# A change to a kernel

A Trainium2 kernel in Tile for eight cores. Each change is traced through the code before it is run; then its result is given, and at the end why.

## The inputs

From the reference program:

~~~python
kernel_name = 'mk_adj_resnorm_d4_adj_r2_f6f165'
~~~

The reference program's inputs, by name, type and shape, before any split over the cores:

~~~text
x: bfloat16 [4096, 128]
adj: bfloat16 [4096, 4096]
L0_gnn_W1: bfloat16 [128, 128]
L0_gnn_f1: bfloat16 [4096]
L0_gnn_W2: bfloat16 [128, 128]
L0_gnn_f2: bfloat16 [4096]
L1_gnn_beta: bfloat16 [1]
L2_gnn_W_msg: bfloat16 [128, 128]
L2_gnn_b_msg: bfloat16 [128]
L2_gnn_W_ih: bfloat16 [384, 128]
L2_gnn_W_hh: bfloat16 [384, 128]
L2_gnn_b_ih: bfloat16 [384]
L2_gnn_b_hh: bfloat16 [384]
L3_gnn_W_self: bfloat16 [128, 128]
L3_gnn_W_neigh: bfloat16 [128, 128]
~~~

## The kernel

This version passes the check below. Parts that the changes do not touch are left out, as marked.

~~~python
import concourse.bass as bass
from concourse import mybir
from concourse.replica_groups import CoreAddress, get_dma_mask_from_physical, logical_to_physical_core_id
F32 = mybir.dt.float32
BF16 = mybir.dt.bfloat16
ALU = mybir.AluOpType
ACT = mybir.ActivationFunctionType
ENG = mybir.EngineType
ROWS = ("core_a", "core_b", "hbm")
GROUP = [list(range(8))]
EPS = 1e-5
EPS_N = 1e-7 * EPS / (128.0 + 1e-7)
CHUNKS = ((0, 1), (1, 1), (2, 2))
OUTS = ((0, 2), (2, 1), (3, 1))
def input_shard_spec():
    return {
        "adj": (ROWS, None),
        "L0_gnn_f1": (ROWS,),
        "L0_gnn_f2": (ROWS,),
    }
def kernel(tc, ins, outs):
    nc = tc.nc
    x, adj, out = ins["x"], ins["adj"], outs[0]
    V, S, T, G = nc.vector, nc.scalar, nc.tensor, nc.gpsimd
# ... lines 25 to 28 left out
    ):
        ones = const.tile([128, 128], BF16, name="ones")
        V.memset(ones[:], 1.0)
        ident = const.tile([128, 128], BF16, name="ident")
        G.affine_select(out=ident[:], in_=ones[:], compare_op=ALU.is_equal, fill=0.0, base=0,
                        pattern=[[-1, 128]], channel_multiplier=1)
        epsc = const.tile([128, 1], F32, name="epsc")
        V.memset(epsc[:], EPS)
        mhalf = const.tile([128, 4], F32, name="mhalf")
        V.memset(mhalf[:], -0.5)
        adjn = const.tile([128, 8, 4, 512], BF16, name="adjn")
        xall = const.tile([128, 8, 4, 128], BF16, name="xall")
# ... lines 41 to 43 left out
        def load_w(eng, *ks):
            for k in ks:
                w[k] = const.tile([128, 128], BF16, name=k)
                eng.dma_start(out=w[k][:], in_=ins[k][:, :])
        f1 = const.tile([128, 4], BF16, name="f1")
        def load_adj(r, a=0, b=4):
            nc.sync.dma_start(out=adjn[:, r, a:b, :], in_=adjv[:, r, a:b, :])
        def load_x(r):
            nc.sync.dma_start(out=xall[:, r, :, :], in_=xv[:, r, :, :])
# ... lines 53 to 63 left out
        f2 = const.tile([128, 4], BF16, name="f2")
        nc.sync.dma_start(out=f2[:], in_=ins["L0_gnn_f2"][:].rearrange("(p t) -> p t", t=4))
        beta = const.tile([128, 1], BF16, name="beta")
        nc.sync.dma_start(out=beta[:], in_=ins["L1_gnn_beta"][:].unsqueeze(0).to_broadcast([128, 1]))
        for k in ("L2_gnn_W_ih", "L2_gnn_W_hh"):
            w[k] = const.tile([128, 3, 128], BF16, name=k)
# ... lines 70 to 72 left out
        xloc = const.tile([128, 4, 128], BF16, name="xloc")
        nc.sync.dma_start(out=xloc[:], in_=x[bass.ds(pid * 512, 512), :].rearrange("(p t) d -> p t d", t=4))
        bmsg = const.tile([128, 1], BF16, name="bmsg")
        nc.sync.dma_start(out=bmsg[:], in_=ins["L2_gnn_b_msg"][:].rearrange("(p o) -> p o", o=1))
        bih = const.tile([128, 3], BF16, name="bih")
        nc.sync.dma_start(out=bih[:], in_=ins["L2_gnn_b_ih"][:].rearrange("(g p) -> p g", p=128))
        bhh = const.tile([128, 3], BF16, name="bhh")
        nc.sync.dma_start(out=bhh[:], in_=ins["L2_gnn_b_hh"][:].rearrange("(g p) -> p g", p=128))
        brow = const.tile([128, 384], BF16, name="brow")
# ... lines 82 to 84 left out
        AT = const.tile([128, 8, 4, 512], BF16, name="AT")
        ET = const.tile([128, 8, 4, 512], BF16, name="ET")
        sets = []
        for k in range(3):
            sets.append([const.tile([128, 8, n * 130], BF16, name="g%d_%d" % (k, c)) for c, (_, n) in enumerate(CHUNKS)])
        names = {"s1": 0, "xw2": 1, "s2": 0, "xn": 1, "x1": 2, "x2": 0, "x3": 1, "fin": 2}
        wid = {n: (130 if n in ("x1", "xw2") else 128) for n in names}
        chs = {n: (OUTS if n == "fin" else CHUNKS) for n in names}
        gfull = {n: [sets[s][c] for c in range(3)] for n, s in names.items()}
        gat = {n: [gfull[n][c][:, :, 0:chs[n][c][1] * wid[n]] for c in range(3)] for n in names if n != "fin"}
        mine = {n: [const.tile([128, chs[n][c][1], wid[n]], BF16, name="m_%s%d" % (n, c)) for c in range(3)] for n in names}
        for n in ("s2", "x2", "x3"):
            mine[n] = [mine[n][c][:] for c in range(2)] + [mine[n][2][:, k:k + 1, :] for k in range(2)]
            gat[n] = gat[n][:2] + [gfull[n][2][:, :, k * 128:(k + 1) * 128] for k in range(2)]
        gfull["fin"] = [sets[2][2], sets[0][2], sets[0][2]]
        gat["fin"] = [sets[2][2][:, :, 0:256], sets[0][2][:, :, 0:128], sets[0][2][:, :, 128:256]]
        fin_sems = [4 * list(names).index("fin") + c for c in range(3)]
        for c in range(3):
            V.memset(mine["x1"][c][:, :, 128:130], 1.0)
            V.memset(mine["xw2"][c][:, :, 128:130], 1.0)
        cc_cm = tc.collective(replica_groups=GROUP, shared_outs=[g[:] for s in sets for g in s], sems=4 * len(names))
        cc = cc_cm.__enter__()
        order = list(names)
        def gather(n, c):
            sem = cc.sems[order.index(n) * 4 + c]
            inc = cc.remote_dma_broadcast_einops(gat[n][c], mine[n][c][:, :, :].rearrange("p t d -> p (t d)"),
                                                 remote_sem=sem, repeat="R p f -> S p R f")
            cc.wait_inc(sem, inc, acquire=[gat[n][c]])
        def xj(n, c, r, tt):
            wd = wid[n]
            return gfull[n][c][:, r, tt * wd:(tt + 1) * wd]
        plan = []
        def at(t, fn, *a):
            plan.append((t, len(plan), fn, a))
        def chain(t, steps):
            for d, fn in steps:
                at(t, fn)
                t += d + 0.2
            return t
        def put(t, steps):
            for o, fn in steps:
                at(t + o, fn)
        def run():
            for t, _, fn, a in sorted(plan, key=lambda e: e[:2]):
                fn(*a)
        def greedy(ops):
            end, free, left = {}, {}, dict(ops)
            while left:
                cand = []
                for n, (prio, eng, dur, deps, fn) in left.items():
                    if all(d in end for d in deps if isinstance(d, tuple)):
                        s = free.get(eng, 0.0)
                        for d in deps:
                            if not isinstance(d, tuple):
                                s = max(s, d)
                            elif ops[d][1] != eng:
                                s = max(s, end[d] + 0.2)
                            elif eng != "PE":
                                s = max(s, end[d] + 0.13)
                        cand.append((round(s, 3), prio, len(cand), n))
                assert cand, [(n, [d for d in e[3] if isinstance(d, tuple) and d not in end]) for n, e in list(left.items())[:4]]
                s, _, _, n = min(cand)
                _, eng, dur, _, fn = left.pop(n)
                if fn:
                    at(s, fn)
                end[n] = s + dur
                if eng:
                    free[eng] = s + dur
            return end
        pools = {}
        def open_pool(key, **kw):
            cm = tc.psum_pool(name=key, **kw)
            pools[key] = (cm, cm.__enter__())
        def close_pool(key):
            pools.pop(key)[0].__exit__(None, None, None)
        def bank(shape, dt, name):
            return pools["pp"][1].tile(shape, dt, name=name, tag="pp")
        ms = tc.manual_schedule(engines={ENG.PE, ENG.DVE, ENG.Activation, ENG.Pool})
        ms.__enter__()
        open_pool("pp", bufs=4)
        wtmp = const.tile([128, 4], BF16, name="wtmp")
        S.activation(wtmp[:], ones[:, 0:4], ACT.Exp)
        pwarm = bank([128, 512], F32, "pwarm")
        for k in range(23):
            T.matmul(pwarm[:, 0:128], ones[:], ones[:], start=True, stop=True)
        acc1 = [accp.tile([128, n * 128], F32, name="a%d" % c, tag="a%d" % c) for c, (_, n) in enumerate(CHUNKS)]
        amx = const.tile([128, 4, 512], BF16, name="amx")
        def load_tr(r, h):
            pt = bank([128, 4, 256], BF16, "pt")
            for t in range(2):
                for q in range(4):
                    T.transpose(pt[:, q, t * 128:(t + 1) * 128], adjn[:, r, 2 * h + t, q:512:4], ident[:])
            o = AT[:, r, :, h * 256:(h + 1) * 256]
            if h == 0:
                V.tensor_copy(o, pt[:])
            else:
                S.copy(o, pt[:])
        tr7 = {}
        def tr7_t(h, g):
            tr7[h, g] = pt = bank([128, 2, 256], BF16, "pt")
            for t in range(2):
                for q in range(2):
                    T.transpose(pt[:, q, t * 128:(t + 1) * 128], adjn[:, 7, 2 * h + t, 2 * g + q:512:4], ident[:])
        def tr7_c(h, g):
            (V.tensor_copy if g else S.copy)(AT[:, 7, 2 * g:2 * g + 2, h * 256:(h + 1) * 256], tr7[h, g][:])
        def max7(h):
            V.tensor_tensor(amx[:, 2 * h:2 * h + 2, :], amx[:, 2 * h:2 * h + 2, :], adjn[:, 7, 2 * h:2 * h + 2, :], ALU.max)
        def load_max(r):
            if r == 1:
                V.tensor_tensor(amx[:], adjn[:, 0, :, :], adjn[:, 1, :, :], ALU.max)
            elif r > 1:
                V.tensor_tensor(amx[:], amx[:], adjn[:, r, :, :], ALU.max)
        def load_mm(r, gs):
            for g in gs:
                t0, nt = CHUNKS[g]
                for t in range(4):
                    T.matmul(acc1[g][:], xall[:, r, t, :], AT[:, r, t, t0 * 128:(t0 + nt) * 128],
                             start=(r == 0 and t == 0), stop=(r == 7 and t == 3))
# ... lines 203 to 210 left out
        MM = 0.066
        def proj_chain(n, wt, c, accs, relu, scale):
            t0, nt = CHUNKS[c]
            h = {}
            def a():
                h["y"] = work.tile([128, nt * 128], BF16, name="yT%d" % c)
                if relu:
                    V.tensor_scalar(h["y"][:], accs[c][:], 0.0, None, ALU.max)
                elif c < 2:
                    S.copy(h["y"][:], accs[c][:])
                else:
                    V.tensor_copy(h["y"][:], accs[c][:])
            def b():
                h["p"] = bank([128, nt, 128], F32, "ps")
                for k in range(nt):
                    T.matmul(h["p"][:, k, :], h["y"][:, k * 128:(k + 1) * 128], wt[:], start=True, stop=True)
            def d():
                if scale is None:
                    V.tensor_copy(mine[n][c][:, :, 0:128], h["p"][:])
                else:
                    V.tensor_tensor(mine[n][c][:, :, 0:128], h["p"][:],
                                    scale[:, t0:t0 + nt].unsqueeze(2).to_broadcast([128, nt, 128]), ALU.mult)
                gather(n, c)
# ... lines 234 to 252 left out
        for t, (_, fn) in zip((2.55, 3.0, 3.35), pc):
            at(T1 + t, fn)
        def stage(n, natural, T0, posts, width=128, seeded=None, gaps=(0, 0), planned=False):
            accs = {}
            gs = [(t * 128, 128) for t in range(4)] if natural else [(t0 * 128, k * 128) for t0, k in CHUNKS]
            def mm(g, c, r, tt, st, sp):
                if g not in accs:
                    accs[g] = accp.tile([128, width if natural else gs[g][1]], F32, name="a%d" % g, tag="a%d" % g)
                if seeded and st:
                    seeded(g, accs)
                a = AT[:, r, CHUNKS[c][0] + tt, gs[g][0]:gs[g][0] + gs[g][1]]
                st = st and not seeded
                if natural:
                    T.matmul(accs[g][:], a, gfull[n][c][:, r, tt * wid[n]:tt * wid[n] + width], start=st, stop=sp)
                else:
                    T.matmul(accs[g][:], xj(n, c, r, tt), a, start=st, stop=sp)
# ... lines 269 to 283 left out
        def warm(t0, t1, every, pool, tag):
            h = {}
            def go():
                if not h:
                    h["t"] = pool().tile([128, 128], F32, name="wm", tag=tag)
                T.matmul(h["t"][:], ones[:], ones[:], start=True, stop=True)
            t = t0
            while t < t1:
                at(t, go)
                t += every
        am = const.tile([128, 4], BF16, name="am")
        amrow = const.tile([128, 512], BF16, name="amrow")
        bwrow = const.tile([128, 512], BF16, name="bwrow")
        bw = const.tile([128, 4], BF16, name="bw")
        hold = {}
        def spread(key, src, dst):
            def a():
                d = work.tile([128, 4, 128], BF16, name="dg")
                V.tensor_tensor(d[:], ident[:].unsqueeze(1).to_broadcast([128, 4, 128]),
                                src[:].unsqueeze(2).to_broadcast([128, 4, 128]), ALU.mult)
                hold[key] = d
            def b():
                hold[key, 1] = bank([128, 512], F32, "pr")
                T.matmul(hold[key, 1][:], ones[:], hold[key][:].rearrange("p t d -> p (t d)"), start=True, stop=True)
            def c():
                V.tensor_copy(dst[:], hold[key, 1][:])
            return [(0.4, a), (0.5, b), (0.4, c)]
        def rm1():
            V.tensor_tensor(amx[:, :, 0:256], amx[:, :, 0:256], amx[:, :, 256:512], ALU.max)
            V.tensor_tensor(amx[:, :, 0:128], amx[:, :, 0:128], amx[:, :, 128:256], ALU.max)
            V.tensor_reduce(am[:], amx[:, :, 0:128], mybir.AxisListType.X, ALU.max)
        f2f = const.tile([128, 4], F32, name="f2f")
        def bw1():
            V.tensor_copy(f2f[:], f2[:])
            c2 = work.tile([128, 4], F32, name="c2")
            V.tensor_scalar(c2[:], am[:], 1.0, 1e9, ALU.subtract, ALU.mult)
            V.tensor_tensor(c2[:], c2[:], c2[:], ALU.mult)
            b2 = work.tile([128, 3], F32, name="b2")
            V.tensor_copy(b2[:, 0:1], beta[:])
            V.tensor_scalar(b2[:, 1:2], beta[:], b2[:, 0:1], float(2.0 ** 50), ALU.mult, ALU.mult)
            V.tensor_scalar(b2[:, 2:3], beta[:], 1.0 / (128.0 + 1e-7), None, ALU.mult)
            V.tensor_scalar(b2[0:1, 0:1], beta[0:1, :], b2[0:1, 0:1], None, ALU.mult)
            V.tensor_scalar(big[:], b2[0:1, 0:1], 2500.0, None, ALU.is_gt)
            V.tensor_scalar(bw[:], c2[:], b2[:, 1:2], b2[:, 2:3], ALU.is_lt, ALU.mult)
        big = const.tile([1, 1], mybir.dt.int32, name="big")
        def load_big():
            hold["big"] = nc.values_load(big[0:1, 0:1], engines={ENG.PE, ENG.DVE, ENG.Activation, ENG.Pool, ENG.SP}, min_val=0, max_val=1)
        difs = {}
        def f_dif(r, h, eng):
            d = work.tile([128, 2, 512], BF16, name="dif", bufs=4)
            eng.tensor_tensor(d[:], AT[:, r, 2 * h:2 * h + 2, :], amrow[:].unsqueeze(1).to_broadcast([128, 2, 512]), ALU.subtract)
            difs[r, h] = d
        def f_exp(r, h):
            S.activation(ET[:, r, 2 * h:2 * h + 2, :], difs[r, h][:], ACT.Exp, scale=1e9)
        todo = [(r, h) for h in range(2) for r in range(8)]
        def exps(t, k, eng=V):
            for q in range(k):
                if todo:
                    rh = todo.pop(0)
                    at(t, f_dif, *rh, eng)
                    t += 0.65 if eng is V else 1.9
                    at(t + 0.15, f_exp, *rh)
        wT = const.tile([128, 7, 128], BF16, name="wT")
        bmsgf = const.tile([128, 1], F32, name="bmsgf")
        bin_ = const.tile([128, 1], F32, name="bin_")
        bhn = const.tile([128, 1], F32, name="bhn")
        cen = const.tile([128, 128], BF16, name="cen")
        wsi = const.tile([128, 2, 128], BF16, name="wsi")
        wq = const.tile([128, 2, 128], BF16, name="wq")
        w3h = const.tile([128, 384], BF16, name="w3h")
        w15 = const.tile([128, 384], BF16, name="w15")
        cw = const.tile([128, 128], BF16, name="cw")
        def gc1():
            pw = bank([128, 8, 128], BF16, "pw")
            T.transpose(pw[:, 0, :], w["L2_gnn_W_msg"][:], ident[:])
            for g in range(3):
                T.transpose(pw[:, 1 + g, :], w["L2_gnn_W_ih"][:, g, :], ident[:])
                T.transpose(pw[:, 4 + g, :], w["L2_gnn_W_hh"][:, g, :], ident[:])
            hold["pw"] = pw
        def gc1v():
            V.tensor_copy(wT[:], hold["pw"][:, 0:7, :])
            V.tensor_scalar(cen[:], ident[:], 1.0 / 128.0, None, ALU.subtract)
            V.tensor_copy(wsi[:, 0, :], w["L3_gnn_W_neigh"][:])
            V.tensor_tensor(wsi[:, 1, :], w["L3_gnn_W_self"][:], ident[:], ALU.add)
        def gc2a():
            hold["pq"] = bank([128, 2, 128], F32, "pq")
            for k in range(2):
                T.matmul(hold["pq"][:, k, :], wsi[:, k, :], cen[:], start=True, stop=True)
        def gc2b():
            V.tensor_copy(wq[:], hold["pq"][:])
        def gc2():
            hold["pc"] = pc = accp.tile([128, 4, 128], F32, name="pc", tag="a2")
            T.matmul(pc[:, 0, :], cen[:], ident[:], start=True, stop=True)
            for k in range(2):
                T.matmul(pc[:, 1 + k, :], wq[:, k, :], cen[:], start=True, stop=True)
            T.matmul(pc[:, 3, :], cen[:], wT[:, 0, :], start=True, stop=True)
        def gc3(k):
            pc = hold["pc"]
            if k < 2:
                V.tensor_scalar((w3h, w15)[k][:], pc[:, 0:3, :].rearrange("p a b -> p (a b)"), (0.5, 1.5)[k], None, ALU.mult)
            else:
                V.tensor_copy(cw[:], pc[:, 3, :])
        def gc4():
            V.tensor_copy(bmsgf[:], bmsg[:])
            V.tensor_copy(bin_[:], bih[:, 2:3])
            V.tensor_scalar(bhn[:], bhh[:, 2:3], 0.5, None, ALU.mult)
        rdeg = const.tile([128, 4], F32, name="rdeg")
        T2 = T1 + 2.65
# ... lines 392 to 394 left out
        exps(T2 + 4.1, 2)
        T3 = stage("s1", False, T2, lambda c, accs: proj_chain("xw2", w["L0_gnn_W2"], c, accs, True, None))
        def post3(t, accs):
            def a():
                V.tensor_scalar(mine["s2"][t][:, 0, :], accs[t][:, 0:128], f2f[:, t:t + 1], None, ALU.mult)
                gather("s2", t)
            def b():
                V.tensor_scalar(rdeg[:, t:t + 1], accs[t][:, 128:129], 1.0, None, ALU.max)
            return [(0.3, a), (0.1, b)]
        exps(T3 + 0.5, 2, G)
# ... lines 405 to 411 left out
        at(T3 + 7.6, gc4)
        T4 = stage("xw2", True, T3, post3, width=129)
        sp_bw = [fn for _, fn in spread("bw", bw, bwrow)]
        at(T4 - 1.6, sp_bw[0])
        at(T4 + 1.0, lambda: V.reciprocal(rdeg[:], rdeg[:]))
        qT = const.tile([128, 512], BF16, name="qT")
        def bn(z, key):
            hold[key, "st"] = work.tile([128, 6], F32, name="st", bufs=6)
            V.bn_stats(hold[key, "st"][:], z)
        def aggr(key):
            hold[key] = work.tile([128, 2], F32, name="mv", bufs=8)
            V.bn_aggr(hold[key][:], hold[key, "st"][:])
        def add_eps(o, key, eps):
            V.tensor_scalar(o, hold[key][:, 1:2], float(eps), None, ALU.add)
        def pow_(key, k):
            hold[key, "rs"] = work.tile([128, k], F32, name="rs%d" % k, bufs=6)
            G.tensor_tensor(hold[key, "rs"][:], hold[key, "ve"][:], mhalf[:, 0:k], ALU.pow)
        def ve(key, k):
            hold[key, "ve"] = work.tile([128, k], F32, name="ve%d" % k, bufs=6)
        def norm(o, z, key, r):
            V.tensor_scalar(o, z, hold[key][:, 0:1], r, ALU.subtract, ALU.mult)
        ops = {}
        TAG = (1, 0, 2, 3)
        def add(t, new):
            for n, (prio, eng, d, deps, fn) in new.items():
                ops[n, t] = (prio, eng, d, [(k, t) if isinstance(k, str) else k for k in deps], fn)
        acc4 = {}
        def mm4(g, c, r):
            if g not in acc4:
                acc4[g] = accp.tile([128, 128], F32, name="s4_%d" % g, tag="a%d" % g)
                T.matmul(acc4[g][:], ident[:], xloc[:, g, :], start=True, stop=False)
            T.matmul(acc4[g][:], AT[:, r, c, g * 128:(g + 1) * 128], xj("s2", min(c, 2), r, max(c - 2, 0)), start=False, stop=(c, r) == (3, 7))
        def post4(t):
            c = min(t, 2)
            k = t - CHUNKS[c][0]
            key = ("4", t)
            sl = slice(t * 128, (t + 1) * 128)
            h = {}
            def b():
                aggr(key)
                ve(key, 1)
                add_eps(hold[key, "ve"][:], key, EPS_N)
                ve(("4x", t), 1)
                add_eps(hold[("4x", t), "ve"][:], key, EPS)
            def d():
                h["xn"] = work.tile([128, 128], BF16, name="xn")
                norm(h["xn"][:], acc4[t][:], key, hold[key, "rs"][:])
            def e():
                if t < 2:
                    h["pt"] = bank([128, 128], BF16, "ptq")[:]
                else:
                    if t == 2:
                        hold["ptq"] = accp.tile([128, 2, 128], BF16, name="ptq23", tag="a1")
                    h["pt"] = hold["ptq"][:, t - 2, :]
                T.transpose(h["pt"], h["xn"][:], ident[:])
            def f():
                V.tensor_copy(mine["xn"][c][:, k, :], h["pt"])
                if t != 2:
                    gather("xn", c)
            def g():
                V.tensor_tensor(qT[:, sl], h["pt"], bwrow[:, sl], ALU.mult)
            def i():
                norm(mine["x1"][c][:, k, 0:128], acc4[t][:], key, hold[("4x", t), "rs"][:])
                if t != 2:
                    gather("x1", c)
            p = t - 300
            return {
                "bn4": (p, "DVE", 0.2, [("mm4", t, 3, 6)], lambda: bn(acc4[t][:], key)),
                "st4": (p, "DVE", 0.41, ["bn4"], b),
                "pow4": (p, "POOL", 0.5, ["st4"], lambda: pow_(key, 1)),
                "xn": (p, "DVE", 0.32, ["pow4"], d),
                "tr4": (p, "PE", 0.07, ["xn"] + ([("x1", 1)] if t > 1 else []), e),
                "cp4": (p, "DVE", 0.13, ["tr4"], f),
                "q4": (p, "DVE", 0.13, ["cp4", ("bwc",)], g),
                "pow4x": (p + 0.5, "POOL", 0.5, ["st4", "pow4", ("pow4", (1, 1, 3, 3)[t])], lambda: pow_(("4x", t), 1)),
                "x1": (p + 0.5, "DVE", 0.32, ["pow4x"], i),
            }
        ops["bwp",] = (-310, "PE", 0.25, [T4 + 0.3], sp_bw[1])
        ops["bwc",] = (-310, "DVE", 0.6, [("bwp",)], sp_bw[2])
        ops["gc2",] = (-60, "PE", 0.27, [("x1", 2), ("sc", 2)], gc2)
        for q in range(3):
            ops["gc3", q] = (-60, "DVE", (0.47, 0.47, 0.2)[q], [("gc2",) if not q else ("gc3", q - 1)], lambda q=q: gc3(q))
        for q, (r, h2) in enumerate(todo):
            ops["dif", q] = (-150 + q, "DVE", 0.6, [T4 + 0.5], lambda r=r, h2=h2: f_dif(r, h2, V))
            ops["ex", q] = (-150 + q, "ACT", 0.95, [("dif", q)], lambda r=r, h2=h2: f_exp(r, h2))
        nex = len(todo)
        s2t = (T4 - 1.2, T4 - 0.1, T4 + 1.2, T4 + 2.2)
        for g in range(4):
            add(g, post4(g))
            for c in range(4):
                for r in range(0, 8, 2):
                    ops["mm4", g, c, r] = (g - 240, "PE", 2 * MM + (MM if (c, r) == (0, 0) else 0), [T4] + ([("mm4", g, c, r - 2)] if r else [s2t[c]] + ([("mm4", g, c - 1, 6)] if c else [])),
                                           lambda g=g, c=c, r=r: (mm4(g, c, r), mm4(g, c, r + 1)))
        for c in range(3):
            t = (0, 1, 3)[c]
            ops["axn", c] = (0, None, 1.1, [("cp4", t)], None)
            ops["ax1", c] = (0, None, 1.1, [("x1", t)], None)
        att_cm = tc.sbuf_pool(name="att", bufs=3)
        def open_att():
            close_pool("pp")
            open_pool("sps", bufs=2, reuse_waits="tile")
            pools["att"] = (att_cm, att_cm.__enter__())
        oacc = {}
        def open_o(t):
            if t < 2:
                o = accp.tile([128, 2, 129], F32, name="o01", tag="a0")
                oacc[0], oacc[1] = o[:, 0, :], o[:, 1, :]
            else:
                oacc[t] = accp.tile([128, 129], F32, name="o%d" % t, tag="a%d" % t)
        sf = const.tile([128, 512], F32, name="sf")
        mk = const.tile([128, 512], F32, name="mk")
        pb = const.tile([128, 512], BF16, name="pb")
        ptb = const.tile([128, 512], BF16, name="ptb")
        mx = const.tile([128, 8], F32, name="mx")
        fsum = const.tile([128, 129], F32, name="fsum")
        fall = const.tile([128, 4, 129], BF16, name="fall")
        G.memset(fall[:], 0.0)
        def fallback():
            fs = accp.tile([128, 512], F32, name="fs", tag="a2")
            fo = accp.tile([128, 129], F32, name="fo", tag="a3")
            big = hold["big"]
            def masked(lhs, rhs, a):
                for q in range(len(rhs)):
                    n = 512 // len(rhs)
                    T.matmul(fs[:, q * n:(q + 1) * n], lhs, rhs[q], start=True, stop=True)
                V.tensor_scalar(mk[:].rearrange("p (a b) -> p a b", a=4), a, 1.0, 1e9, ALU.subtract, ALU.mult)
                V.tensor_tensor(sf[:], fs[:], mk[:], ALU.add)
            with tc.If(big != 0):
                with tc.For_i(0, 4) as t:
                    q = qT[:, bass.ds(t * 128, 128)]
                    for k in range(8):
                        c, r = k // 2, 4 * (k % 2)
                        o = max(c - 2, 0) * 128
                        masked(q, [gfull["xn"][min(c, 2)][:, r:r + 4, o:o + 128]], adjn[:, r:r + 4, bass.ds(t, 1), c:512:4].rearrange("p a o b -> p (a o) b"))
                        V.tensor_reduce(mx[:, k:k + 1], sf[:], mybir.AxisListType.X, ALU.max)
                    V.tensor_reduce(mx[:, 0:1], mx[:], mybir.AxisListType.X, ALU.max)
                    V.tensor_scalar(mx[:, 1:2], mx[:, 0:1], -1.0, None, ALU.mult)
                    V.memset(fsum[:], 0.0)
                    for k in range(8):
                        c, r = k // 2, 4 * (k % 2)
                        o = max(c - 2, 0)
                        masked(q, [gfull["xn"][min(c, 2)][:, r:r + 4, o * 128:o * 128 + 128]], adjn[:, r:r + 4, bass.ds(t, 1), c:512:4].rearrange("p a o b -> p (a o) b"))
                        S.activation(pb[:], sf[:], ACT.Exp, bias=mx[:, 1:2])
                        for a in range(4):
                            T.matmul(fs[:, a * 128:(a + 1) * 128], pb[:, a * 128:(a + 1) * 128], ident[:], start=True, stop=True)
                        V.tensor_copy(ptb[:], fs[:])
                        for a in range(4):
                            T.matmul(fo[:], ptb[:, a * 128:(a + 1) * 128], gfull["x1"][min(c, 2)][:, r + a, o * 130:o * 130 + 129], start=a == 0, stop=a == 3)
                        V.tensor_tensor(fsum[:], fo[:], fsum[:], ALU.add)
                    V.reciprocal(mx[:, 0:1], fsum[:, 128:129])
                    V.tensor_scalar(fall[:, bass.ds(t, 1), 0:129].rearrange("p o d -> p (o d)"), fsum[:], mx[:, 0:1], None, ALU.mult)
                V.memset(ET[:], 0.0)
                V.memset(qT[:], 0.0)
                for k in Ps:
                    if k not in summed:
                        V.memset(Ps[k][:], 0.0)
                for t in range(2):
                    if t == 0:
                        T.matmul(oacc[t][:, :], ident[:], ET[:, 0, 0, 0:129], start=False, stop=True)
                    T.matmul(oacc[t][:, :], ident[:], fall[:, t, :], start=t == 0, stop=False)
        units = []
        for half in range(2):
            for c in range(2):
                for r in (0, 4):
                    units.append((half * 256, 2, [(c, r + q, 0) for q in range(4)]))
            if half == 0:
                for r in (0, 2, 4, 6):
                    units.append((0, 2, [(2, r + q // 2, q % 2) for q in range(4)]))
        for t in (2, 3):
            for r in (0, 4):
                units.append((t * 128, 1, [(2, r + q // 2, q % 2) for q in range(8)]))
        nu = len(units)
        Ps = {}
        def scores(k):
            if k == 0:
                open_att()
            i0, nt, bl = units[k]
            sp = pools["sps"][1].tile([128, len(bl), nt * 128], F32, name="sp", tag="sp")
            for q, (c, r, tt) in enumerate(bl):
                T.matmul(sp[:, q, :], xj("xn", c, r, tt), qT[:, i0:i0 + nt * 128], start=True, stop=True)
            Ps[k] = sp
        def expo(k):
            i0, nt, bl = units[k]
            e = pools["att"][1].tile([128, len(bl), nt * 128], BF16, name="e")
            S.activation(e[:], Ps[k][:], ACT.Exp)
            Ps[k] = e
        def mask(k):
            i0, nt, bl = units[k]
            e = Ps[k]
            P = pools["att"][1].tile([128, len(bl), nt * 128], BF16, name="P")
            c, r, _ = bl[0]
            if c < 2:
                V.tensor_tensor(P[:], e[:], ET[:, r:r + 4, c, i0:i0 + nt * 128], ALU.mult)
            else:
                V.tensor_tensor(P[:].rearrange("p (a b) i -> p a b i", b=2), e[:].rearrange("p (a b) i -> p a b i", b=2),
                                ET[:, r:r + len(bl) // 2, 2:4, i0:i0 + nt * 128], ALU.mult)
            Ps[k] = P
        first = [True] * 4
        summed = set()
        def pv_mm(k):
            summed.add(k)
            i0, nt, bl = units[k]
            for t in range(i0 // 128, i0 // 128 + nt):
                lastu = max(q for q in range(nu) if units[q][0] <= t * 128 < units[q][0] + units[q][1] * 128)
                o = t * 128 - i0
                if t not in oacc:
                    open_o(t)
                    if t > 1:
                        T.matmul(oacc[t][:, :], ident[:], fall[:, t, :], start=True, stop=False)
                        first[t] = False
                for q, (c, r, tt) in enumerate(bl):
                    T.matmul(oacc[t][:, :], Ps[k][:, q, o:o + 128], gfull["x1"][c][:, r, tt * 130:tt * 130 + 129],
                             start=first[t] and t != 1, stop=(k == lastu and q == len(bl) - 1 and t != 0))
                    first[t] = False
        at(T4 + 1.5, load_big)
        for k, (i0, nt, bl) in enumerate(units):
            c = bl[0][0]
            need = [("axn", c)] + [("q4", t) for t in range(i0 // 128, i0 // 128 + nt)]
            ops["sc", k] = (k - 100 if k else -250, "PE", 0.53, need + ([("exp", k - 2)] if k > 1 else []), lambda k=k: scores(k))
            ops["exp", k] = (k - 100, "ACT", 0.92, [("sc", k)] + ([("mask", k - 3)] if k > 2 else []), lambda k=k: expo(k))
            ops["mask", k] = (k - 100, "DVE", 0.6, [("exp", k)] + [("ex", q) for q in range(nex)][:nex if c == 2 or True else 0] + ([("apv", k - 3)] if k > 2 else []), lambda k=k: mask(k))
            ops["apv", k] = (k - 102.5, "PE", 0.53, [("mask", k), ("ax1", c)] + ([("gc3", 2)] if k == 8 else []), lambda k=k: pv_mm(k))
        x2T = const.tile([128, 512], BF16, name="x2T")
        def post5(t):
            ts = (t,)
            key = ("5", t)
            zs = {}
            def a(t):
                zs[t] = work.tile([128, 128], BF16, name="z5", bufs=4)
                zs[t, 1] = work.tile([128, 1], F32, name="rz", bufs=4)
                V.reciprocal(zs[t, 1][:], oacc[t][:, 128:129])
            def b(t):
                c = min(t, 2)
                V.scalar_tensor_tensor(zs[t][:], oacc[t][:, 0:128], zs[t, 1][:], mine["x1"][c][:, t - CHUNKS[c][0], 0:128], ALU.mult, ALU.add)
            def d(k):
                ve(key, 1)
                add_eps(hold[key, "ve"][:, k:k + 1], ("5", ts[k], 1), EPS)
            def e(k):
                t = ts[k]
                zs[t, 2] = work.tile([128, 128], BF16, name="x2n", bufs=3)
                norm(zs[t, 2][:], zs[t][:], ("5", t, 1), hold[key, "rs"][:, k:k + 1])
            def zt(t):
                zs[t, 3] = scratch(t, BF16, "zt")
                T.transpose(zs[t, 3][:], zs[t][:], ident[:])
            def zc(t):
                zs[t, 4] = work.tile([128, 128], BF16, name="zT", bufs=3)
                (V.tensor_copy if t < 2 else S.copy)(zs[t, 4][:], zs[t, 3][:])
            def px(t):
                zs[t, 5] = scratch(t, F32, "px")
                T.matmul(zs[t, 5][:], zs[t, 4][:], cw[:], start=True, stop=True)
            def j(t):
                V.tensor_scalar(mine["x2"][t][:, 0, :], zs[t, 5][:], hold[key, "rs"][:, ts.index(t):ts.index(t) + 1], None, ALU.mult)
                gather("x2", t)
            def xt(t):
                zs[t, 6] = scratch(t, BF16, "xt")
                T.transpose(zs[t, 6][:], zs[t, 2][:], ident[:])
            def xc(t):
                V.tensor_copy(x2T[:, t * 128:(t + 1) * 128], zs[t, 6][:])
            def stats():
                aggr(("5", t, 1))
                d(0)
            p, p2 = (t - 3, t - 2.5) if t > 1 else (t - 50, t - 50)
            c_eng, c_dur = ("ACT", 0.25) if t > 1 else ("DVE", 0.13)
            return {
                "a": (p, "DVE", 0.07, [("apv", (7, 7, 13, 15)[t])], lambda: a(t)),
                "b": (p, "DVE", 0.26, ["a"], lambda: b(t)),
                "zt": (p, "PE", 0.07, ["b"], lambda: zt(t)),
                "zc": (p, c_eng, c_dur, ["zt"], lambda: zc(t)),
                "px": (p, "PE", 0.07, ["zc"], lambda: px(t)),
                "bn": (p, "DVE", 0.2, ["b"], lambda: bn(zs[t][:], ("5", t, 1))),
                "stats": (p, "DVE", 0.33, ["bn"], stats),
                "pow5": (p, "POOL", 0.5, ["stats"], lambda: pow_(key, 1)),
                "j": (p, "DVE", 0.2, ["px", "pow5"], lambda: j(t)),
                "arr": (p, None, 1.1, ["j"], None),
                "xn5": (p2, "DVE", 0.13, ["pow5"], lambda: e(0)),
                "xt": (p2, "PE", 0.07, ["xn5", ("close",)] if t > 1 else ["xn5", "j"], lambda: xt(t)),
                "xc": (p2, "DVE", 0.13, ["xt"], lambda: xc(t)),
            }
        def scratch(t, dt, name):
            return bank([128, 128], dt, name) if t > 1 and name == "xt" else accp.tile([128, 128], dt, name="%s%d" % (name, t), tag="a%d" % TAG[t])
        def close_att():
            close_pool("sps")
            open_pool("pp", bufs=4, reuse_waits="tile")
        ops["close",] = (0, None, 0, [("exp", nu - 1)], close_att)
        hn = const.tile([128, 512], BF16, name="hn")
        def prep6(t):
            sl = slice(t * 128, (t + 1) * 128)
            h = {}
            def a():
                h["ph"] = bank([128, 128], F32, "ph")
                T.matmul(h["ph"][:], wT[:, 6, :], x2T[:, sl], start=True, stop=True)
            def b():
                S.activation(hn[:, sl], h["ph"][:], ACT.Identity, scale=0.5, bias=bhn[:])
            return {"ph": (t, "PE", 0.07, ["xc", ("close",)], a), "hn": (t, "ACT", 0.25, ["ph"], b)}
        s3 = const.tile([128, 4, 128], F32, name="s3")
        acc6 = {}
        def mm6(g, c, r):
            if g not in acc6:
                acc6[g] = accp.tile([128, 128], F32, name="s6_%d" % g, tag="a%d" % TAG[g])
            T.matmul(acc6[g][:], xj("x2", min(c, 2), r, max(c - 2, 0)), AT[:, r, c, g * 128:(g + 1) * 128], start=(c, r) == (0, 0), stop=(c, r) == (3, 7))
        def gru(t):
            sl = slice(t * 128, (t + 1) * 128)
            h = {}
            def wt(key, dt):
                h[key] = work.tile([128, 128], dt, name=key, bufs=3)
                return h[key]
            def relu():
                S.activation(wt("msg", BF16)[:], acc6[t][:], ACT.Relu, bias=bmsgf[:])
            def pre():
                h["p"] = accp.tile([128, 3, 128], F32, name="gates%d" % t, tag="a%d" % TAG[t - 1]) if 0 < t < 3 else bank([128, 3, 128], F32, "gates")
                h["z3"] = bank([128, 384], F32, "z3")
                T.matmul(h["z3"][:], x2T[:, sl], w15[:], start=True, stop=False)
                for g in range(2):
                    T.matmul(h["p"][:, g, :], wT[:, 4 + g, :], x2T[:, sl], start=(g == 0), stop=False)
                    T.matmul(h["p"][:, g, :], brow[:, g * 128:(g + 1) * 128], ones[:], start=False, stop=False)
            def rz():
                for g in range(2):
                    T.matmul(h["p"][:, g, :], wT[:, 1 + g, :], h["msg"][:], start=False, stop=(g == 1))
            def trz():
                h["trz"] = work.tile([128, 2, 128], BF16, name="trz", bufs=3)
                S.activation(h["trz"][:], h["p"][:, 0:2, :], ACT.Tanh, scale=0.5)
            def v():
                V.tensor_tensor(wt("v", BF16)[:], h["trz"][:, 0, :], hn[:, sl], ALU.mult)
            def pv():
                T.matmul(h["p"][:, 2, :], wT[:, 3, :], h["msg"][:], start=True, stop=False)
                T.matmul(h["p"][:, 2, :], ident[:], hn[:, sl], start=False, stop=False)
                T.matmul(h["p"][:, 2, :], ident[:], h["v"][:], start=False, stop=True)
            def ozg():
                G.tensor_tensor(wt("u", BF16)[:], h["trz"][:, 1, :], x2T[:, sl], ALU.mult)
                G.tensor_scalar(wt("oz", BF16)[:], h["trz"][:, 1, :], -1.0, 1.0, ALU.mult, ALU.add)
            def nt():
                S.activation(wt("nT", BF16)[:], h["p"][:, 2, :], ACT.Tanh, bias=bin_[:])
            def z3g():
                T.matmul(h["z3"][:], h["u"][:], w3h[:], start=False, stop=False)
            def et():
                V.tensor_tensor(wt("eT", BF16)[:], h["oz"][:], h["nT"][:], ALU.mult)
            def z3e():
                T.matmul(h["z3"][:], h["eT"][:], w3h[:], start=False, stop=True)
            def var():
                bn(h["z3"][:, 0:128], ("6", t))
            def var2():
                aggr(("6", t))
                ve(("6", t), 1)
                add_eps(hold[("6", t), "ve"][:], ("6", t), EPS)
            def x3():
                V.tensor_scalar(mine["x3"][t][:, 0, :], h["z3"][:, 128:256], hold[("6", t), "rs"][:], None, ALU.mult)
                gather("x3", t)
            def st():
                S.activation(s3[:, t, :], h["z3"][:, 256:384], ACT.Copy, scale=hold[("6", t), "rs"][:])
            return {
                "relu": (t, "ACT", 0.25, [("mm", t, 3, 6)], relu),
                "pre": (t, "PE", 0.46, ([("relu", t - 1)] if t else [("close",)]) + ["xc"], pre),
                "rz": (t, "PE", 0.13, ["relu", "pre"], rz),
                "trz": (t, "ACT", 0.27, ["rz"], trz),
                "v": (t, "DVE", 0.13, ["trz", "hn"], v),
                "ozg": (t, "POOL", 0.64, ["trz"], ozg),
                "pv": (t, "PE", 0.2, ["v", "trz"], pv),
                "nt": (t, "ACT", 0.25, ["pv"], nt),
                "z3g": (t, "PE", 0.2, ["ozg"], z3g),
                "et": (t, "DVE", 0.13, ["ozg", "nt"], et),
                "z3e": (t, "PE", 0.2, ["et", "z3g"], z3e),
                "var": (t, "DVE", 0.2, ["z3e"], var),
                "var2": (t, "DVE", 0.4, ["var"], var2),
                "pow": (t, "POOL", 0.5, ["var2"], lambda: pow_(("6", t), 1)),
                "x3": (t, "DVE", 0.26, ["pow"], x3),
                "st": (t, "ACT", 0.25, ["x3"], st),
            }
        for t in range(4):
            add(t, post5(t))
        for t in range(4):
            add(t, prep6(t))
            add(t, gru(t))
        for g in range(4):
            for c in range(4):
                for r in range(0, 8, 2):
                    ops["mm", g, c, r] = (g - 0.9, "PE", 2 * MM, ([("mm", g, c, r - 2)] if r else [("mm", g, c - 1, 6)] if c else [("px", g), ("xt", g), ("xc", g)] if g < 2 else [("j", g)]) + [("arr", c)],
                                          lambda g=g, c=c, r=r: (mm6(g, c, r), mm6(g, c, r + 1)))
        outv = out[:, :].rearrange("(r p t) d -> p r t d", p=128, t=4)
        acc7 = {}
        def mm7(g, c, r):
            if g not in acc7:
                acc7[g] = accp.tile([128, 128], F32, name="s7_%d" % g, tag="a%d" % TAG[g])
            T.matmul(acc7[g][:], AT[:, r, c, g * 128:(g + 1) * 128], xj("x3", min(c, 2), r, max(c - 2, 0)), start=(c, r) == (0, 0), stop=(c, r) == (3, 7))
        def post7(t):
            c = max(t - 1, 0)
            h = {}
            def a():
                h["z"] = work.tile([128, 128], F32, name="z", bufs=4)
                V.scalar_tensor_tensor(h["z"][:], acc7[t][:], rdeg[:, t:t + 1], s3[:, t, :], ALU.mult, ALU.add)
            def d():
                h["sq"] = work.tile([128, 128], F32, name="sq", bufs=2)
                ve(("7", t), 1)
                V.tensor_tensor_reduce(h["sq"][:], h["z"][:], h["z"][:], 1.0 / 128.0, EPS, ALU.mult, ALU.add, hold[("7", t), "ve"][:])
            def f():
                S.activation(mine["fin"][c][:, t - OUTS[c][0], :], h["z"][:], ACT.Copy, scale=hold[("7", t), "rs"][:])
            return {
                "z7": (t + 10, "DVE", 0.26, [("mm7", t, 3, 6), "st"], a),
                "sq7": (t + 10, "DVE", 0.26, ["z7"], d),
                "pow7": (t + 10, "POOL", 0.5, ["sq7"], lambda: pow_(("7", t), 1)),
                "fin": (t + 10, "ACT", 0.25, ["pow7"], f),
            }
        for t in range(4):
            add(t, post7(t))
            ops["arr3", t] = (0, None, 1.1, [("x3", t)], None)
        for g in range(4):
            for c in range(4):
                for r in range(0, 8, 2):
                    ops["mm7", g, c, r] = (g + 10, "PE", 2 * MM, [("mm7", g, c, r - 2)] if r else [("arr3", c), ("mm7", g, c - 1, 6) if c else ("nt", g + 1) if g < 2 else ("relu", g)],
                                           lambda g=g, c=c, r=r: (mm7(g, c, r), mm7(g, c, r + 1)))
        E6 = greedy(ops)
        FB = max(E6["sc", 5], E6["x1", 3], E6["gc3", 2]) + 0.01
        assert FB < min(E6["apv", 7], E6["apv", 8])
        at(FB, fallback)
        def send(cs):
            for arm in tc.SwitchCoreId([ENG.Pool], n=512):
                rank = arm.logical % 8
                phys = [logical_to_physical_core_id(arm.logical - rank + r, arm.node_id_4) for r in range(8)]
                masks = [get_dma_mask_from_physical(p, phys[0]) for p in phys]
                first = CoreAddress.from_physical(phys[0])
                for c in cs:
                    sem = cc.sems[fin_sems[c]]
                    cc.remote_dma(gat["fin"][c][:, rank, :], mine["fin"][c][:, :, :].rearrange("p t d -> p (t d)"), remote_sem=sem,
                                  pid=first.pnc, routing_id=first.rid, dma_engine_mask=masks[rank])
                    if rank == 0:
                        cc.wait_inc(sem, sum(m.bit_count() for m in masks), acquire=[gat["fin"][c]])
        at(max(E6["fin", 0], E6["fin", 1]) - 0.24, send, (0,))
        run()
        send((1, 2))
        with tc.If(pid == 0):
            for c in range(2):
                nc.sync.dma_start(out=outv[:, :, 2 * c:2 * c + 2, :],
                                  in_=gfull["fin"][c][:, :, 0:256].rearrange("p r (t d) -> p r t d", d=128))
        ms.__exit__(None, None, None)
        pools["att"][0].__exit__(None, None, None)
        cc_cm.__exit__(None, None, None)
        close_pool("pp")
~~~

## The check

Each version is built for the chip and then run in the instruction-level simulator with its race detector on. The run must end, and the outputs must be finite and agree with the reference within bounds. A version can fail by a data race, a semaphore race, a deadlock, NaN or inf, wrong values, a read of memory that it has not written, or a refusal by the build. The simulator fills memory that was never written with NaN and refuses most reads of bytes that still belong to an earlier tile. Tile gives a tile its slot at its first write; tiles of one tag take their slots in the order in which the code first writes them, while other ready work may be reordered; a deadlock over slots is found when the kernel is built.

## Change 1, to the kernel above

~~~diff
--- before.py
+++ after.py
@@ -93,15 +93,15 @@
         gfull = {n: [sets[s][c] for c in range(3)] for n, s in names.items()}
         gat = {n: [gfull[n][c][:, :, 0:chs[n][c][1] * wid[n]] for c in range(3)] for n in names if n != "fin"}
         mine = {n: [const.tile([128, chs[n][c][1], wid[n]], BF16, name="m_%s%d" % (n, c)) for c in range(3)] for n in names}
-        for n in ("s2", "x2", "x3"):
+        for c in range(3):
+            V.memset(mine["x1"][c][:, :, 128:130], 1.0)
+            V.memset(mine["xw2"][c][:, :, 128:130], 1.0)
+        for n in ("s2", "xn", "x1", "x2", "x3"):
             mine[n] = [mine[n][c][:] for c in range(2)] + [mine[n][2][:, k:k + 1, :] for k in range(2)]
-            gat[n] = gat[n][:2] + [gfull[n][2][:, :, k * 128:(k + 1) * 128] for k in range(2)]
+            gat[n] = gat[n][:2] + [gfull[n][2][:, :, k * wid[n]:(k + 1) * wid[n]] for k in range(2)]
         gfull["fin"] = [sets[2][2], sets[0][2], sets[0][2]]
         gat["fin"] = [sets[2][2][:, :, 0:256], sets[0][2][:, :, 0:128], sets[0][2][:, :, 128:256]]
         fin_sems = [4 * list(names).index("fin") + c for c in range(3)]
-        for c in range(3):
-            V.memset(mine["x1"][c][:, :, 128:130], 1.0)
-            V.memset(mine["xw2"][c][:, :, 128:130], 1.0)
         cc_cm = tc.collective(replica_groups=GROUP, shared_outs=[g[:] for s in sets for g in s], sems=4 * len(names))
         cc = cc_cm.__enter__()
         order = list(names)
@@ -442,8 +442,6 @@
                 T.matmul(acc4[g][:], ident[:], xloc[:, g, :], start=True, stop=False)
             T.matmul(acc4[g][:], AT[:, r, c, g * 128:(g + 1) * 128], xj("s2", min(c, 2), r, max(c - 2, 0)), start=False, stop=(c, r) == (3, 7))
         def post4(t):
-            c = min(t, 2)
-            k = t - CHUNKS[c][0]
             key = ("4", t)
             sl = slice(t * 128, (t + 1) * 128)
             h = {}
@@ -465,15 +463,13 @@
                     h["pt"] = hold["ptq"][:, t - 2, :]
                 T.transpose(h["pt"], h["xn"][:], ident[:])
             def f():
-                V.tensor_copy(mine["xn"][c][:, k, :], h["pt"])
-                if t != 2:
-                    gather("xn", c)
+                V.tensor_copy(mine["xn"][t][:, 0, :], h["pt"])
+                gather("xn", t)
             def g():
                 V.tensor_tensor(qT[:, sl], h["pt"], bwrow[:, sl], ALU.mult)
             def i():
-                norm(mine["x1"][c][:, k, 0:128], acc4[t][:], key, hold[("4x", t), "rs"][:])
-                if t != 2:
-                    gather("x1", c)
+                norm(mine["x1"][t][:, 0, 0:128], acc4[t][:], key, hold[("4x", t), "rs"][:])
+                gather("x1", t)
             p = t - 300
             return {
                 "bn4": (p, "DVE", 0.2, [("mm4", t, 3, 6)], lambda: bn(acc4[t][:], key)),
@@ -484,7 +480,7 @@
                 "cp4": (p, "DVE", 0.13, ["tr4"], f),
                 "q4": (p, "DVE", 0.13, ["cp4", ("bwc",)], g),
                 "pow4x": (p + 0.5, "POOL", 0.5, ["st4", "pow4", ("pow4", (1, 1, 3, 3)[t])], lambda: pow_(("4x", t), 1)),
-                "x1": (p + 0.5, "DVE", 0.32, ["pow4x"], i),
+                "x1": (p + 0.5 if t < 2 else t - 98.0, "DVE", 0.32, ["pow4x"], i),
             }
         ops["bwp",] = (-310, "PE", 0.25, [T4 + 0.3], sp_bw[1])
         ops["bwc",] = (-310, "DVE", 0.6, [("bwp",)], sp_bw[2])
@@ -502,10 +498,9 @@
                 for r in range(0, 8, 2):
                     ops["mm4", g, c, r] = (g - 240, "PE", 2 * MM + (MM if (c, r) == (0, 0) else 0), [T4] + ([("mm4", g, c, r - 2)] if r else [s2t[c]] + ([("mm4", g, c - 1, 6)] if c else [])),
                                            lambda g=g, c=c, r=r: (mm4(g, c, r), mm4(g, c, r + 1)))
-        for c in range(3):
-            t = (0, 1, 3)[c]
-            ops["axn", c] = (0, None, 1.1, [("cp4", t)], None)
-            ops["ax1", c] = (0, None, 1.1, [("x1", t)], None)
+        for t in range(4):
+            ops["axn", t] = (0, None, 1.3, [("cp4", t)], None)
+            ops["ax1", t] = (0, None, 1.3, [("x1", t)], None)
         att_cm = tc.sbuf_pool(name="att", bufs=3)
         def open_att():
             close_pool("pp")
@@ -575,8 +570,9 @@
                 for r in (0, 4):
                     units.append((half * 256, 2, [(c, r + q, 0) for q in range(4)]))
             if half == 0:
-                for r in (0, 2, 4, 6):
-                    units.append((0, 2, [(2, r + q // 2, q % 2) for q in range(4)]))
+                for tt in range(2):
+                    for r in (0, 4):
+                        units.append((0, 2, [(2, r + q, tt) for q in range(4)]))
         for t in (2, 3):
             for r in (0, 4):
                 units.append((t * 128, 1, [(2, r + q // 2, q % 2) for q in range(8)]))
@@ -599,9 +595,9 @@
             i0, nt, bl = units[k]
             e = Ps[k]
             P = pools["att"][1].tile([128, len(bl), nt * 128], BF16, name="P")
-            c, r, _ = bl[0]
-            if c < 2:
-                V.tensor_tensor(P[:], e[:], ET[:, r:r + 4, c, i0:i0 + nt * 128], ALU.mult)
+            c, r, tt = bl[0]
+            if nt > 1:
+                V.tensor_tensor(P[:], e[:], ET[:, r:r + 4, c + tt, i0:i0 + nt * 128], ALU.mult)
             else:
                 V.tensor_tensor(P[:].rearrange("p (a b) i -> p a b i", b=2), e[:].rearrange("p (a b) i -> p a b i", b=2),
                                 ET[:, r:r + len(bl) // 2, 2:4, i0:i0 + nt * 128], ALU.mult)
@@ -625,12 +621,12 @@
                     first[t] = False
         at(T4 + 1.5, load_big)
         for k, (i0, nt, bl) in enumerate(units):
-            c = bl[0][0]
-            need = [("axn", c)] + [("q4", t) for t in range(i0 // 128, i0 // 128 + nt)]
+            cs = sorted({c + tt for c, r, tt in bl})
+            need = [("axn", c) for c in cs] + [("q4", t) for t in range(i0 // 128, i0 // 128 + nt)]
             ops["sc", k] = (k - 100 if k else -250, "PE", 0.53, need + ([("exp", k - 2)] if k > 1 else []), lambda k=k: scores(k))
             ops["exp", k] = (k - 100, "ACT", 0.92, [("sc", k)] + ([("mask", k - 3)] if k > 2 else []), lambda k=k: expo(k))
-            ops["mask", k] = (k - 100, "DVE", 0.6, [("exp", k)] + [("ex", q) for q in range(nex)][:nex if c == 2 or True else 0] + ([("apv", k - 3)] if k > 2 else []), lambda k=k: mask(k))
-            ops["apv", k] = (k - 102.5, "PE", 0.53, [("mask", k), ("ax1", c)] + ([("gc3", 2)] if k == 8 else []), lambda k=k: pv_mm(k))
+            ops["mask", k] = (k - 100, "DVE", 0.6, [("exp", k)] + [("ex", q) for q in range(nex)] + ([("apv", k - 3)] if k > 2 else []), lambda k=k: mask(k))
+            ops["apv", k] = (k - 102.5, "PE", 0.53, [("mask", k)] + [("ax1", c) for c in cs] + ([("gc3", 2), ("x1", 3), ("sc", 6)] if k > 6 else []), lambda k=k: pv_mm(k))
         x2T = const.tile([128, 512], BF16, name="x2T")
         def post5(t):
             ts = (t,)
@@ -642,7 +638,7 @@
                 V.reciprocal(zs[t, 1][:], oacc[t][:, 128:129])
             def b(t):
                 c = min(t, 2)
-                V.scalar_tensor_tensor(zs[t][:], oacc[t][:, 0:128], zs[t, 1][:], mine["x1"][c][:, t - CHUNKS[c][0], 0:128], ALU.mult, ALU.add)
+                V.scalar_tensor_tensor(zs[t][:], oacc[t][:, 0:128], zs[t, 1][:], mine["x1"][t][:, 0, 0:128], ALU.mult, ALU.add)
             def d(k):
                 ve(key, 1)
                 add_eps(hold[key, "ve"][:, k:k + 1], ("5", ts[k], 1), EPS)
@@ -819,8 +815,8 @@
                     ops["mm7", g, c, r] = (g + 10, "PE", 2 * MM, [("mm7", g, c, r - 2)] if r else [("arr3", c), ("mm7", g, c - 1, 6) if c else ("nt", g + 1) if g < 2 else ("relu", g)],
                                            lambda g=g, c=c, r=r: (mm7(g, c, r), mm7(g, c, r + 1)))
         E6 = greedy(ops)
-        FB = max(E6["sc", 5], E6["x1", 3], E6["gc3", 2]) + 0.01
-        assert FB < min(E6["apv", 7], E6["apv", 8])
+        FB = max(E6["sc", 6], E6["x1", 3], E6["gc3", 2]) + 0.01
+        assert FB < min(E6["apv", k] for k in range(7, nu))
         at(FB, fallback)
         def send(cs):
             for arm in tc.SwitchCoreId([ENG.Pool], n=512):
~~~

### Trace

1. Hunks in order.
 - Setup: "xn" and "x1" join the list of names split into four gathers. `mine[n]` becomes four access patterns, `gat[n]` gets two column slices of chunk 2 with step `wid[n]`, and the two memset lines move above the split.
 - `post4`: drops `c`, `k`; `f` and `i` write `mine["xn"][t][:, 0, :]` and `mine["x1"][t][:, 0, 0:128]` and gather for every t. The planning priority of "x1" changes for t = 2, 3.
 - `axn`/`ax1`: four keys, 1.3 instead of 1.1.
 - `units`: the four chunk-2 units of half 0 become (tt = 0, r = 0, 4) and (tt = 1, r = 0, 4).
 - `mask`: branch on `nt > 1`, index `c + tt` into ET.
 - Dependencies of "sc" and "apv" use `cs`; apv 7 and up also need gc3 2, x1 3, sc 6.
 - `post5.b` reads `mine["x1"][t][:, 0, 0:128]`.
 - `FB` uses sc 6, and the assert covers apv 7 to nu-1.

2. Setup shapes. `wid["x1"]` is 130 and `wid["xn"]` 128. The chunk-2 tile is [128, 8, 260]. The x1 slices are columns 0:130 and 130:260; the xn slices are 0:128 and 128:256. `xj` reads `tt * wd`, and `pv_mm` reads `tt * 130:tt * 130 + 129`, so senders and readers agree. For s2 the new step is 128, unchanged. `mine["x1"][2][:, k:k + 1, :]` is [128, 1, 130], and `gather` rearranges it to 130 columns, matching the slice.

3. Are columns 128:130 of `mine["x1"]` still written before they are sent? The memsets run over c = 0..2 while `mine["x1"][2]` is still the whole [128, 2, 130] tile, so both k get 1.0. `i` writes only 0:128. Closed by the moved lines standing before the split.

4. Semaphores. `order.index(n) * 4 + c`: xn is index 3, giving 12..15; x1 is index 4, giving 16..19; x2 starts at 20. With 8 names `sems` is 32, and `fin_sems` are 28..30. The new indices 15 and 19 belong to nobody else, and each is used by one gather. No wait can be met by another increment.

5. May xn slice 2 be sent before t = 3 is ready without overwriting xw2 (set 1) on a peer that still reads it? `gather("xn", 2)` follows `mm4(2, 3, 6)`, which reads s2 chunks 0..3 of all ranks. A peer's s2[t] comes from `accs[t]` of its xw2 stage after its last matmul. Having all four of them means that the peer's xw2 reads are finished. Set 2 holds only x1 and later fin, so early x1 slices overwrite nothing. The race question closes on the s2 reads.

6. Do the neighbours in one `mine` tile collide? `x1` for t = 3 writes k = 1 while the DMA may be reading k = 0; the ranges are disjoint. Each destination slice likewise has its own columns.

7. Units by hand: 0,1 are c = 0; 2,3 are c = 1; 4,5 are (2, r..r+3, 0); 6,7 are (2, r..r+3, 1); 8..11 are half 1 with c = 0, 1; 12,13 are t = 2; 14,15 are t = 3. So nu = 16, as before, and `post5`'s (7, 7, 13, 15) still names the last units. For unit 6, `mask` reads `ET[:, 0:4, 3, 0:256]`, [128, 4, 256], equal to P and e. For unit 8, tt = 0 and c = 0, so the index is 0. For unit 12, nt = 1, the else branch reads `ET[:, 0:4, 2:4, 256:384]`, eight blocks in (r, tt) order, matching `bl`. Score tiles stay at 1024 fp32, two banks each, two slots.

8. Dependency keys. `cs` gives [0], [1], [2], [3] or [2, 3], and `axn`/`ax1` exist for 0..3. Is there a cycle in `greedy`? apv 7 needs x1 3, sc 6 and gc3 2. sc 6 needs cp4 3 and exp 4; exp 4 needs sc 4 and mask 1; mask 1 needs no apv. gc3 2 needs gc2, which needs x1 2 and sc 2. mask 7 needs apv 4, which needs x1 2 only. None leads back to apv 7.

9. Where does the fallback land? It takes `fs` from tag a2 and `fo` from a3. The a2 sequence is acc4[2], pc, fs, o2; a3 is acc4[3], fo, o3. FB lies after x1 3 (last reader of acc4[3]) and after gc3 2 (last reader of pc, and behind x1 2). o2 and o3 are opened by the first half-1 apv, unit 8 at the earliest.
 The assert compares FB with the *end* times in E6, while tracing uses start times. Could an apv start at the end of sc 6, 0.01 ahead of FB? apv 8 needs mask 8, exp 8, sc 8, and sc 8 needs exp 6, which needs sc 6. So it starts well later. apv 7 needs exp 7 and mask 7 after sc 7; sc 7 waits for exp 5 while sc 6 waits for exp 4, so sc 6 goes ahead. The DVE predecessors add 0.2. The slot order holds.

10. Does the fallback find its names? It reads `oacc[0]`, `oacc[1]`, which apv 0 opens. Only mask 0 and ax1 0 gate apv 0, and its priority is -102.5; sc 6 comes after exp 4, hence after mask 1 and a chain of four exps at 0.92. FB is later than before, which helps. All xn gathers are traced (sc 4 and sc 6 need cp4 2 and 3), and so are x1 2 and 3, so its reads of both slices follow their gathers. q4 3 follows cp4 3 by 0.13, against 1.3 or more for sc 6.

11. Is the fallback's result still consistent if apv 6 precedes it? At t = 0 it restarts the bank with `start=t == 0`. The Trainium skill's PSUM page says such a matmul clears the bits of the whole bank, so oacc[1] in the same bank is overwritten next by `fall[:, 1, :]`. Units not in `summed` are zeroed in `Ps`, and ET is zero. apv 7, the unit with the stop for t = 1, is traced later. Consistent.

12. Could apv 6 be traced after `a` of post5, which waits only on apv 7? Units 6 and 7 need the same ax1 3. mask 6 precedes mask 7 through exp 6, and apv 7 has the greater priority number and extra dependencies. So apv 6 comes first.

13. The later x1 priority for t = 2, 3 changes only ties in planning. gc2 still needs x1 2, and tr4 of t > 1 still needs x1 1 before a1 is reused by `ptq23`. Queue deadlock, slots apart: every closure is traced after the closures it depends on, so in-order engines have no backward wait on them. The two extra gathers follow their own DVE writes.

14. Peers' overwrites later on: x2 into set 0 follows apv 7, which comes after x1[3] from every peer, so their `mm4` reads of s2 are over. x3 into set 1 follows x2[3] of all peers, hence their last xn scores. Parts of `stage` and `proj_chain` are left out; the printed calls use s1, xw2 and s2, whose layout is unchanged.

15. Weighing: no fault was found. The riskiest new access is the early broadcast of xn slice 2 into set 1, closed by `mm4(2, 3, 6)` needing every peer's s2. Next is the fallback's slot order, closed by sc 8 needing exp 6. What remains is how waits on x1 slices behave when they are first met inside the `If`, which the printed lines do not settle. The forecast is a pass.

Verdict before the run: it passes the check (chance of passing: 82 in 100).

### Result

The version passed the check.

## Why change 1 passed

A near version deadlocked:

~~~text
concourse.bass_interp.DeadlockException: Deadlock detected!
Tile fs_1368 (needed by I-1370, BassTileConditionalBlock from kernel.py::534) is waiting for a slot of tag 'a2' of pool 'accp' (bufs=1); all of that tag's slots are held by o2_1346.
If the tiles on a line above must be live at the same time, raise bufs= for their tag or give some of them another tag.
Core 0, ins I-1542, InstMatmult from kernel.py::619 deadlocked waiting for instruction I-1534, InstMemset from kernel.py::562 to complete in instruction I-1542
Core 0, ins I-1542, InstMatmult from kernel.py::619 deadlocked waiting for instruction I-1540, InstMatmult from kernel.py::566 to start in instruction I-1542
[cut]
~~~

From that version to this one:

~~~diff
--- before.py
+++ after.py
@@ -627,5 +627,5 @@
             ops["exp", k] = (k - 100, "ACT", 0.92, [("sc", k)] + ([("mask", k - 3)] if k > 2 else []), lambda k=k: expo(k))
             ops["mask", k] = (k - 100, "DVE", 0.6, [("exp", k)] + [("ex", q) for q in range(nex)] + ([("apv", k - 3)] if k > 2 else []), lambda k=k: mask(k))
-            ops["apv", k] = (k - 102.5, "PE", 0.53, [("mask", k)] + [("ax1", c) for c in cs] + ([("gc3", 2), ("x1", 3), ("sc", 6)] if k in (7, 8) else []), lambda k=k: pv_mm(k))
+            ops["apv", k] = (k - 102.5, "PE", 0.53, [("mask", k)] + [("ax1", c) for c in cs] + ([("gc3", 2), ("x1", 3), ("sc", 6)] if k > 6 else []), lambda k=k: pv_mm(k))
         x2T = const.tile([128, 512], BF16, name="x2T")
         def post5(t):
@@ -817,5 +817,5 @@
         E6 = greedy(ops)
         FB = max(E6["sc", 6], E6["x1", 3], E6["gc3", 2]) + 0.01
-        assert FB < min(E6["apv", 7], E6["apv", 8])
+        assert FB < min(E6["apv", k] for k in range(7, nu))
         at(FB, fallback)
         def send(cs):
~~~

The risky place is the order in which tiles of tag `a2` are first written: `fs` in `fallback` must come before `o2`, opened by `open_o(2)` from the first `pv_mm` of a t = 2 unit. Those units are 8 to 13: units 8 to 11 have `i0 = 256` and cover t = 2 and 3. Tile gives slots of one tag in written order, and `accp` shows `bufs=1` for it.

The line that keeps this is `[("gc3", 2), ("x1", 3), ("sc", 6)] if k > 6`. It makes every apv from 7 on start after the three ends whose maximum, plus 0.01, is `FB`. The assert over `range(7, nu)` now covers them all.

In the near version only apv 7 and 8 had these dependencies. Since `o2` holds the slot, `greedy` placed an apv that opens it before FB, and the assert over apv 7 and 8 did not see it. The printed dependencies leave apv 9 for this: mask k waits for apv k - 3, so apv 10 and 11 stand behind apv 7 and 8, and apv 12 behind apv 9, while mask 9 waits for apv 6 only. The message fits: `fs_1368` waits for `a2`, "held by o2_1346". `o2` stays live until post5, whose apv 13 matmuls come later on PE than the fallback, so neither side can proceed. The message names the slot holder; which unit opened `o2` is not printed.

The deciding rule, slots by first write and one slot per tag here, comes from the stated build rule and the message.

On a chip. No chip run of this version is shown, and a pass in the simulator leaves that open.

The trace in hindsight. Step 9 decided it: it asked whether `fs` precedes `o2` and tied this to apv starting after FB. Its reach was too narrow.

Step 9 is right in "the first half-1 apv, unit 8 at the earliest": units 8 to 11 have `i0 = 256`, so unit 8 does open `o2` and `o3`. What it lacks is unit 9: it checked apv 7 and 8 only, while apv 9 opens both tiles if it comes first, and `k > 6` covers it. Step 15's "closed by sc 8 needing exp 6" is false: the near version has that dependency too and deadlocked; the dependencies for `k > 6` close it.

Step 13's "changes only ties in planning" is true: `p + 0.5` is -297.5 for t = 2 and the new value is -96.0, but `min(cand)` compares the start time first and the priority only where start times are equal.

Step 3 and step 7 recount correctly. The doubt about waits first met inside the `If` is settled for this check by the pass.

To carry over. When a planned schedule inserts a block that needs a single-slot tag, check that every operation able to open that tag's next tile is ordered behind the block, not just the first few by number.
